# A change to a kernel

A Trainium2 kernel in raw Bass. Each change is traced through the code before it is run; then its result is given, and at the end why.

## The inputs

The reference program's inputs, by name, type and shape:

~~~text
x: float32 [6250, 256]
src: int32 [100000]
dst: int32 [100000]
edge_attr_2: float32 [100000, 2]
edge_weight: float32 [100000]
L0_gnn_W: float32 [256, 8, 32]
L0_gnn_att_src: float32 [8, 32]
L0_gnn_att_dst: float32 [8, 32]
L0_gnn_bias: float32 [256]
L1_gnn_W1: float32 [256, 512]
L1_gnn_b1: float32 [512]
L1_gnn_gamma1: float32 [512]
L1_gnn_beta1: float32 [512]
L1_gnn_W2: float32 [512, 256]
L1_gnn_b2: float32 [256]
L1_gnn_gamma2: float32 [256]
L1_gnn_beta2: float32 [256]
L2_gnn_W: float32 [256, 256]
L2_gnn_b: float32 [256]
L3_gnn_W_forward: float32 [64, 256]
L3_gnn_W_reverse: float32 [64, 256]
L3_gnn_attn_forward: float32 [1, 4, 64]
~~~

## The kernel

This version passes the check below. Parts that the changes do not touch are left out, as marked.

~~~python
from contextlib import ExitStack
import numpy as np
import concourse.bass as bass
from concourse import mybir
F32 = mybir.dt.float32
I32 = mybir.dt.int32
ALU = mybir.AluOpType
ACT = mybir.ActivationFunctionType
AXX = mybir.AxisListType.X
P = 128
NODES = 6250
EDGES = 100000
FEAT = 256
# ... lines 14 to 19 left out
STEPS = CHUNKS + NODE_TILES - 1
GROUP = 16
GROUPS = -(-STEPS // GROUP)
LOT = 7
LOTS = NODE_TILES // LOT
STEPS_PAD = GROUPS * GROUP
# ... lines 26 to 34 left out
ROW0 = FEAT + HEADS0
# ... lines 36 to 67 left out
        self.up = (sem, by)
# ... lines 69 to 78 left out
    def at(self, name, k=0):
        return self(k * len(self.names) + self.names.index(name))
    def done(self, name):
        assert self.names[self.given % len(self.names)] == name, (name, self.given)
        self.given += 1
        return self.up
# ... lines 85 to 87 left out
    def take(self, n):
        span = Span(self.sem, self.given, n, self.by)
        self.given += n * self.by
        return span
# ... lines 92 to 98 left out
def bcast(ap, axis, shape):
    return ap.unsqueeze(axis).to_broadcast(shape)
# ... lines 101 to 106 left out
class Dense:
    def __init__(self, signals, source, k_chunks, weights, width, ring, turn_banks, banks, ident):
        turned, kept, product = signals
        self.turned, self.kept, self.product = (s.take(NODE_TILES) for s in (turned, kept, product))
        self.source, self.k_chunks, self.weights, self.width = source, k_chunks, weights, width
# ... lines 112 to 127 left out
    def multiply(self, e, j, taken):
# ... lines 129 to 131 left out
        for k in range(self.k_chunks):
            t = e.matmul(self.out(j), self.ring[:, j % 2, k * P:(k + 1) * P], self.weights[:, k, :],
# ... lines 134 to 197 left out
def build(nc, io):
    ctx = ExitStack()
    with ctx:
        def sb(name, width, dt=F32, rows=P):
            return ctx.enter_context(nc.sbuf_tensor(name, [rows, width], dt))
        def signal(name, by=1):
            return Signal(ctx.enter_context(nc.semaphore(name)), by)
        def dram(name, shape, dt=F32):
            return nc.dram_tensor(name, shape, dt, kind="Internal").ap()
        reg_x = sb("reg_x", max(NODE_TILES * FEAT, 3 * GROUP * (ROW0 + 1)))
# ... lines 208 to 228 left out
        psum = [ctx.enter_context(nc.psum_tensor(f"bank{k}", [P, 512], F32)) for k in range(8)]
        tab_h0 = dram("tab_h0", [NODES_PAD, ROW0])
        tab_x1 = dram("tab_x1", [NODES_PAD, FEAT])
        tab_xs = dram("tab_xs", [NODES_PAD, FEAT])
        tab_h2 = dram("tab_h2", [NODES_PAD, FEAT])
        tab_x2 = dram("tab_x2", [NODES_PAD, FEAT])
        tab_h3 = dram("tab_h3", [NODES_PAD, ROW3])
        slot_dram = dram("slot_dram", [STEP_BLOCKS * P, 1], I32)
        x_sb = reg_x[:, 0:NODE_TILES * FEAT].rearrange("p (t f) -> p t f", f=FEAT)
        acc = reg_acc[:, :].rearrange("p (t f) -> p t f", f=ACC_W)
        sums = acc[:, :, 0:FEAT]
        eps_col = small[:, 440:441]
        rings_a = reg_b[:, 6700:6840]
        cells_a, cells_b = Cells(adst[:, 0:80], 8), Cells(adst[:, 80:160], 8)
        degree, root_degree = adst[:, 160:160 + NODE_TILES], adst[:, 220:220 + NODE_TILES]
        recip = reg_b[:, 7000:7000 + NODE_TILES * HEADS0].rearrange("p (t h) -> p t h", h=HEADS0)
        s_load = signal("loads", 16)
        s_ends = signal("ends_loaded", 16)
        s_rowload = signal("rows_loaded", 16)
        s_store = signal("stores", 16)
        s_edge_rows, s_edge_more = signal("edge_rows_loaded", 16), signal("edge_values_loaded", 16)
        s_xtile = [signal(f"x_tile{k}_loaded", 16) for k in range(XTILES)]
        s_normed = [signal(f"x_tile{k}_stored", 16) for k in range(XTILES)]
        s_close = {n: signal(f"{n}_close") for n in ("vector", "scalar")}
        s_shift = signal("pair_shifted")
        s_lot = [signal(f"x_lot{k}_loaded", 16) for k in range(LOTS)]
        s_stage = [signal(f"stage{k}_stored", 16) for k in range(3)]
        s_slot = [signal(f"arrival{k}", 16) for k in range(ARRIVALS)]
        s_landed = [signal(f"pass{k}_landed") for k in (1, 2, 3, 4)]
        s_free = signal("slot_free")
        s_group = [signal(f"group{k}_gathered", 16) for k in range(3)]
        v_order, p_order, a_order, t_order = (
            signal(f"{n}_order") for n in ("vector", "gpsimd", "scalar", "tensor"))
        s_turned, s_turned2 = signal("tile_turned"), signal("hidden_turned")
        s_kept, s_kept2 = signal("tile_kept"), signal("hidden_kept")
        s_product, s_product2 = signal("dense_product"), signal("dense_product2")
        s_taken, s_taken2 = signal("product_taken"), signal("product2_taken")
        s_row_turned, s_row_kept = signal("edge_row_turned"), signal("edge_row_kept")
        norm_a = [signal(f"norm_{n}") for n in ("stats", "moments", "root", "inverse", "shift", "scaled")]
        norm_b = [signal(f"norm2_{n}") for n in ("stats", "moments", "root", "inverse", "shift", "scaled")]
        s_hot, s_edge, s_added = signal("hot_made"), signal("edge_product"), signal("product_added")
# ... lines 270 to 275 stand in the diff
        s_degree, s_gamma, s_beta = signal("degree_scaled"), signal("gamma_scaled"), signal("beta_added")
        s_cleared, s_hidden = signal("sums_cleared"), signal("hidden_made")
        s_hid_in, s_hid_v = signal("hidden_root"), signal("hidden_normed")
        small_i = small[:, 0:P].bitcast(I32)
        part_i = small[:, P:P + 1].bitcast(I32)
        part = small[:, 130:131]
        group_i = small[:, 135:136].bitcast(I32)
        c_first, c_next, key = small[0:T, 444:445], small[0:T, 445:446], small[0:T, 448:449]
        up_and_next, cut_of, most_key, is_most = (small[0:T, a:b] for a, b in ((446, 448), (170, 172), (172, 173), (173, 174)))
        cut_at, turn_by = small[:, 174:176], small[:, 176:177]
        of_tile, place, ends_at, is_before, starts_at, group_of = (small[0:T, 180 + k:181 + k] for k in range(6))
        base_i = small[0:1, 186:187].bitcast(I32)
        tile_off_rank = small[0:T, 452:455]
        rank = tile_off_rank[:, 2:3]
        ranked_chunk, ranked_most = small[:, 456:456 + STEP_BLOCKS], small[:, 463:463 + STEP_BLOCKS]
        ranked_over, ranked_under = small[:, 470:470 + STEP_BLOCKS], small[:, 330:330 + STEP_BLOCKS]
        ranked_idx = small[:, 477:477 + STEP_BLOCKS].bitcast(I32)
        ranked_all = small[:, 484:484 + 3 * STEP_BLOCKS].rearrange("p (b k) -> p b k", k=3)
        ranked_node = small[:, 505:505 + STEP_BLOCKS]
        step_i = small[:, 144:144 + STEP_BLOCKS].bitcast(I32)
        step_no = small[:, 160:160 + STEP_BLOCKS]
        position = small[:, 340:340 + STEP_BLOCKS]
        ones_row = small[0:1, 200:200 + P]
        lap_i = small[:, 350:350 + STEP_BLOCKS].bitcast(I32)
        slot_of = small[:, 360:360 + STEP_BLOCKS]
        slot_i = small[:, 370:370 + STEP_BLOCKS].bitcast(I32)
        landed_of = small[:, 380:380 + STEP_BLOCKS]
        end_dst = reg_a[0:1, 800:800 + CHUNKS].bitcast(I32)
        end_tile = reg_a[0:1, 1600:1600 + CHUNKS].bitcast(I32)
        through_i = reg_a[0:1, 5700:5700 + POSITIONS].bitcast(I32)
        begun = reg_a[0:T, 3200:3200 + POSITIONS]
        adst_twice = reg_a[:, 4790:4790 + 2 * T * HEADS0]
        spare = scratch[:, 3 * GROUP * ROW3 + 7488 + STEPS_PAD:]
        WIDE = STEP_BLOCKS * P
        end_f = reg_a[0:1, 4000:4000 + CHUNKS]
        end_all = reg_a[0:T, 800:800 + CHUNKS]
        end_hits = reg_a[0:T, 1600:1600 + CHUNKS]
        key_diag, at_rank = (reg_a[0:T, 2400 + 50 * k:2400 + 50 * k + T] for k in range(2))
        ones_wide = reg_b[0:T, 3 * STEP_BLOCKS * P:3 * STEP_BLOCKS * P + P]
# ... lines 315 to 329 left out
        head_starts = reg_b[0:1, 4 * STEPS_PAD:4 * STEPS_PAD + GROUPS]
        carried = reg_b[:, 4 * STEPS_PAD + 64:4 * STEPS_PAD + 64 + GROUPS]
        counts = reg_acc[:, 0:2 * STEPS_PAD]
        ones_col = reg_acc[:, 2 * STEPS_PAD:2 * STEPS_PAD + 1]
        goes_on = reg_acc[0:1, 2000:2000 + GROUPS]
        going = reg_acc[0:1, 2100:2100 + GROUPS]
# ... lines 336 to 338 left out
        stage = [at[:, 0:LOT * ROW0].rearrange("p (t f) -> p t f", f=ROW0)
                 for at in (reg_b[:, 3520:], reg_b[:, 3520 + LOT * ROW0:], spare)]
        pre_p = p_order.named("iota part step line rest_clear")
        pre_v = v_order.named(
            "iota_row part ident step_no ones_row end_tile end_f ones_wide line prod_src w_src prod_dst w_dst "
# ... lines 344 to 379 left out
        def prep_gpsimd(e):
            e.iota(small_i, pattern=[[1, P]], base=0, channel_multiplier=0).then_inc(*pre_p.done("iota"))
            e.iota(part_i, pattern=[[0, 1]], base=0, channel_multiplier=1).then_inc(*pre_p.done("part"))
# ... lines 383 to 413 left out
        def prep_tensor(e):
# ... lines 415 to 419 left out
            for i in range(FLAGS + 7):
# ... lines 421 to 440 left out
                if i == 18:
# ... lines 442 to 444 left out
                    e.matmul(psum[7][0:1, 0:T], part[0:T, :], at_rank, start=True, stop=True)
# ... lines 446 to 467 left out
                if i == FLAGS + 6:
                    e.wait_ge(*pre_v.at("going_less"))
                    e.matmul(psum[4][:, 0:GROUPS], ones_row, going, start=True,
# ... lines 471 to 479 left out
        def step_flags(e, i):
# ... lines 481 to 512 left out
            if i == FLAGS + 6:
# ... lines 514 to 523 left out
                e.tensor_scalar(carried, psum[4][:, 0:GROUPS], part, None,
                                ALU.is_equal).then_inc(*pre_v.done("carried"))
        def score_weights(e, att_row, where, name):
            e.tensor_tensor(prod0, w0[:, :, 0:FEAT], bcast(att_row, 1, [P, 2, FEAT]),
# ... lines 528 to 531 left out
        def ranks(e, i):
# ... lines 533 to 537 left out
            if i == 3:
                e.wait_ge(*pre_v.at("ends"))
                e.tensor_scalar(end_hits, end_all, part[0:T, :], 0.0, ALU.is_lt, ALU.add,
# ... lines 541 to 543 left out
            if i == 4:
                e.wait_ge(*pre_v.at("first"))
                e.tensor_scalar(end_hits, end_all, part[0:T, :], 0.0, ALU.is_le, ALU.add,
# ... lines 547 to 554 left out
                e.scalar_tensor_tensor(out=key, in0=part[0:T, :], scalar=float(64 * T - 64 * RANKED + 1), in1=most_key,
                                       op0=ALU.mult, op1=ALU.add).then_inc(*pre_v.done("key"))
                e.scalar_tensor_tensor(out=up_and_next[:, 0:1], in0=c_next, scalar=2.0, in1=part[0:T, :], op0=ALU.add,
                                       op1=ALU.add)
                e.tensor_scalar(up_and_next[:, 1:2], part[0:T, :], 1.0, None,
# ... lines 560 to 569 left out
            if i == 6:
                e.wait_ge(*pre_t.at("cuts"))
                e.tensor_copy(cut_at, psum[7][:, 0:2]).then_inc(*pre_v.done("cut_at"))
                e.scalar_tensor_tensor(out=place, in0=c_first, scalar=1.0, in1=part[0:T, :], op0=ALU.add,
                                       op1=ALU.add).then_inc(*pre_v.done("place_part"))
                e.wait_ge(*pre_v.at("cut_at"))
                e.tensor_tensor(is_before, part[0:T, :], cut_at[0:T, 1:2], ALU.is_lt).then_inc(*pre_v.done("is_before"))
                e.tensor_tensor(rank, part[0:T, :], cut_at[0:T, 1:2], ALU.subtract).then_inc(*pre_v.done("rank_less"))
# ... lines 578 to 585 left out
                e.tensor_copy(tile_off_rank[:, 0:1], part[0:T, :]).then_inc(*pre_v.done("tile_off_a"))
# ... lines 587 to 668 left out
        def prep_vector(e):
            e.wait_ge(*pre_p.at("iota"))
            e.tensor_copy(iota_row[:, :], small_i).then_inc(*pre_v.done("iota_row"))
            e.wait_ge(*pre_p.at("part"))
            e.tensor_copy(part, part_i).then_inc(*pre_v.done("part"))
            e.wait_ge(*pre_v.at("part"))
            e.tensor_scalar(ident[:, :], iota_row[:, :], part, None, ALU.is_equal).then_inc(*pre_v.done("ident"))
# ... lines 676 to 689 left out
            for i in range(FLAGS + 7):
                if inside(i - 4, NODE_TILES):
# ... lines 692 to 695 left out
                    e.tensor_copy(stage[a % 3][:, j % LOT, :], dense0.out(j)[:, 0:ROW0])
                    e.tensor_copy(adst_twice.rearrange("p (k t h) -> p k t h", k=2, h=HEADS0)[:, :, j, :],
                                  bcast(dense0.out(j)[:, ROW0:ACC_W], 1, [P, 2, HEADS0])).then_inc(*h_taken.up)
# ... lines 699 to 724 left out
            e.wait_ge(*pre_t.at("carried"))
            e.wait_ge(*pre_rows.end)
            e.wait_ge(*src_loaded.end)
            for k in range(3):
                e.wait_ge(*stored[k].end)
        rank_regs = {}
        def load_ranks(e, name, t0):
            if name not in rank_regs:
                rank_regs[name] = [e.alloc_register(f"rank{k}") for k in range(2 * GROUP)]
            a = t0 % (2 * GROUP)
            e.load(rank_regs[name][a:a + GROUP], rank_row[0:1, t0:t0 + GROUP])
        slot_regs = {}
        def load_slots(e, name, t0):
            if name not in slot_regs:
                slot_regs[name] = ([e.alloc_register(f"slot{k}") for k in range(GROUP)],
                                   [e.alloc_register(f"part{k}") for k in range(2)])
            n = min(GROUP, STEPS_PAD - t0)
            e.load(slot_regs[name][0][0:n], slot_row[:, t0:t0 + n])
        def slot_rows(e, name, t, a, b):
            words, parts = slot_regs[name]
            e.reg_alu(parts[0], words[t % GROUP], PLACE_BITS, op=ALU.logical_shift_right)
            v = e.snap(parts[0], min_val=0, max_val=(SLOTS - 1) * FEAT)
            return scratch[:, bass.DynSlice(v + a if a else v, b - a)]
        def chunks_needed(e, name, t):
            words, parts = slot_regs[name]
            e.reg_alu(parts[1], words[t % GROUP], PLACES - 1, op=ALU.bitwise_and)
            return e.snap(parts[1], min_val=1, max_val=POSITIONS)
        end_regs = []
        def load_ends(e, c0, n):
            if not end_regs:
                end_regs.extend(e.alloc_register(f"end{k}") for k in range(ENDS_AT_ONCE + 1))
            e.load(end_regs[0:n], ends_row[0:1, c0:c0 + n])
        def steps_through(e, c):
            e.reg_alu(end_regs[ENDS_AT_ONCE], end_regs[c % ENDS_AT_ONCE], PLACES - 1, op=ALU.bitwise_and)
            return e.snap(end_regs[ENDS_AT_ONCE], min_val=1, max_val=STEPS)
        def rank_value(e, name, t):
            return e.snap(rank_regs[name][t % (2 * GROUP)], min_val=0, max_val=NODE_TILES - 1)
        def sums_of(e, i, a, b):
# ... lines 763 to 769 stand in the diff
        at_b = [4 * STEPS_PAD + 128]
        def cut(width, rows=P):
            at_b[0] += width
            return reg_b[0:rows, at_b[0] - width:at_b[0]]
        upright, turned3 = cut(3 * P), cut(3 * P)
        first, second = cut(2 * P), cut(2 * P)
        dst_part = cut(P)
        both = cut(2 * P)
        begin_col = cut(2)
        node_both = cut(2 * H)
        shrink0 = cut(H)
        step_masks, tails, states, begins = (cut(2 * P, rows=1) for _ in range(4))
# ... lines 782 to 787 stand in the diff
        bias0_load = s_load.take(1)
        bias0 = reg_w[:, 0:FEAT]
        x_tiles = reg_w[:, FEAT:(1 + XTILES) * FEAT].rearrange("p (s f) -> p s f", f=FEAT)
        c_stats, c_recip, c_moments = small[:, 0:6], small[:, 8:8 + HEADS0], (small[:, 16:18], small[:, 18:20])
        c_in, c_roots, c_inverse, c_off = small[:, 20:24], small[:, 24:28], small[:, 28:32], small[:, 32:34]
        x_tile = [s_xtile[k].take(len(range(k, T, XTILES))) for k in range(XTILES)]
        normed = [s_normed[k].take(len(range(k, T, XTILES))) for k in range(XTILES)]
        cl_v = s_close["vector"].named("den degree recip mean biased residual stats moments variance", T)
        cl_s = s_shift.named("inverse shift0 shift1", T // 2 + 1)
        cl_a = s_close["scalar"].named("roots scaled0 degree0 scaled1 degree1", T // 2 + 1)
        x1_stored = s_store.take(T)
        def closing(i):
            return [(k, i - LAST_OF_RANK[k] - LAG0 + 1) for k in range(T) if inside(i - LAST_OF_RANK[k] - LAG0, 8)]
        def rooting(i):
            ends = [(m, range(2 * m, min(2 * m + 2, T))) for m in range(T // 2 + 1)]
            return [(m, ks, i - LAST_OF_RANK[ks[-1]] - LAG0 - 7) for m, ks in ends
                    if inside(i - LAST_OF_RANK[ks[-1]] - LAG0 - 8, 8)]
        def closed_at(k, a, b):
            return acc[:, k, a:b]
        def close_vector(e, i):
            for k, n in closing(i):
                x = x_tiles[:, k % XTILES, :]
                if n == 1:
                    e.wait_ge(*added0(LAST_OF_RANK[k]))
                    e.tensor_scalar(c_recip, closed_at(k, FEAT, FEAT + H), 1e-16, None,
                                    ALU.add).then_inc(*cl_v.done("den"))
                    e.tensor_scalar(c_in[:, k % 2:k % 2 + 1], closed_at(k, FEAT + H, FEAT + H + 1), 1.0, None,
                                    ALU.add).then_inc(*cl_v.done("degree"))
                if n == 2:
                    e.wait_ge(*cl_v.at("den", k))
                    e.reciprocal(c_recip, c_recip).then_inc(*cl_v.done("recip"))
                if n == 3:
                    v = closed_at(k, 0, FEAT).rearrange("p (h d) -> p h d", h=H)
                    e.wait_ge(*cl_v.at("recip", k))
                    e.tensor_tensor(v, v, bcast(c_recip, 2, [P, H, D]), ALU.mult).then_inc(*cl_v.done("mean"))
                if n == 4:
                    v = closed_at(k, 0, FEAT)
                    e.wait_ge(*cl_v.at("mean", k))
                    e.wait_ge(*bias0_load.end)
# ... lines 827 to 834 left out
                    e.bn_stats(c_stats, x).then_inc(*cl_v.done("stats"))
                if n == 7:
                    e.wait_ge(*cl_v.at("stats", k))
                    e.bn_aggr(c_moments[k % 2], c_stats).then_inc(*cl_v.done("moments"))
                if n == 8:
                    e.wait_ge(*cl_v.at("moments", k))
                    e.tensor_scalar(c_in[:, 2 + k % 2:3 + k % 2], c_moments[k % 2][:, 1:2], LN_EPS, None,
                                    ALU.add).then_inc(*cl_v.done("variance"))
            for m, ks, n in rooting(i):
                if n == 4:
                    if m:
                        e.wait_ge(*cl_a.at("degree1", m - 1))
                    e.wait_ge(*cl_a.at("roots", m))
                    e.reciprocal(c_inverse, c_roots).then_inc(*cl_s.done("inverse"))
                if n == 5:
                    e.wait_ge(*cl_s.at("inverse", m))
                    for k in ks:
                        e.scalar_tensor_tensor(
                            out=c_off[:, k % 2:k % 2 + 1], in0=c_moments[k % 2][:, 0:1], scalar=-1.0,
                            in1=c_inverse[:, 2 + k % 2:3 + k % 2], op0=ALU.mult,
                            op1=ALU.mult).then_inc(*cl_s.done(f"shift{k % 2}"))
        def close_scalar(e, i):
            for m, ks, n in rooting(i):
                if n == 1:
                    e.wait_ge(*cl_v.at("variance", ks[-1]))
                    e.activation(c_roots, c_in, ACT.Sqrt).then_inc(*cl_a.done("roots"))
                if n >= 6 and n - 6 < len(ks):
                    k = ks[n - 6]
                    x, c = x_tiles[:, k % XTILES, :], k % 2
                    e.wait_ge(*cl_s.at(f"shift{c}", m))
                    e.activation(x, x, ACT.Identity, scale=c_inverse[:, 2 + c:3 + c],
                                 bias=c_off[:, c:c + 1]).then_inc(*cl_a.done(f"scaled{c}"))
                    e.wait_ge(*cl_a.at(f"scaled{c}", m))
                    e.mul(closed_at(k, 0, FEAT), x, c_inverse[:, c:c + 1]).then_inc(*cl_a.done(f"degree{c}"))
        got0 = [s_group[k].take(S * len(range(k, GROUPS, 3))) for k in range(3)]
        ch_v = s_chain["vector"].named(
            "capped first over_in back_states states level_in level_out second_up second node bent_node larger below_node "
            "part_added larger_added shrink_less bent shrink below", GROUPS)
        ch_t = s_chain["tensor"].named(
            "turned3 hots0 hots1 dst0 tails hots2 dst1 hots3 begins dst2 dst3 larger", GROUPS)
        ch_a = s_chain["scalar"].named(
            "upright hot0 kept3 hot1 kept_hot0 step_masks hot2 kept_tails kept_hot1 hot3 begins kept_hot2 kept_hot3 "
            "begin_col part shrink weights", GROUPS)
        far0 = s_far.take(STEPS_PAD)
        weighted0 = s_weighted.take(STEPS_PAD)
        product0, added0 = s_edge.take(STEPS_PAD), s_added.take(STEPS_PAD)
        scaled0, denscaled0 = s_scaled.take(GROUPS - 1), s_denscaled.take(GROUPS - 1)
        def group0(g):
            return rows0[:, g % 3 * S:(g % 3 + 1) * S, :], slice(g * S, (g + 1) * S)
        def group0_landed(g):
            return got0[g % 3](S * (g // 3 + 1) - 1)
        def heads_gpsimd(e):
            for k in range(3):
                e.wait_ge(*stored[k].end)
            e.wait_ge(*dense0.product.end)
            e.wait_ge(*row_kept(STEP_BLOCKS - 1))
            for t in range(STEPS_PAD):
                if t >= 3 * S:
                    e.wait_ge(*product0(t - 3 * S))
                e.indirect_dma_start(
                    rows0[:, t % (3 * S), 0:ROW0], None, tab_h0,
                    bass.IndirectOffsetOnAxis(ap=src_idx[:, t:t + 1], axis=0)).then_inc(*got0[t // S % 3].up)
            for k in range(3):
                e.wait_ge(*got0[k].end)
            e.wait_ge(*h0_v.at("src_at"))
            e.tensor_copy(src_idx[:, 0:POSITIONS], src_at_i).then_inc(*h0_p.done("src_idx"))
        def heads_sync(e):
            prep_over(e)
            e.dma_start(reg_w[:, 0:FEAT], io["bias0"].partition_broadcast(P)).then_inc(*bias0_load.up)
            regs = [e.alloc_register(f"closed{k}") for k in range(XTILES)]
            def rows(table, k):
                v = e.snap(regs[k % XTILES], min_val=0, max_val=T - 1)
                return table.rearrange("(t p) f -> p t f", p=P)[:, bass.DynSlice(v, 1), :]
            def load_tile(k):
                if k >= XTILES:
                    e.wait_ge(*normed[k % XTILES](k // XTILES - 1))
                e.load(regs[k % XTILES], closed_row[0:1, k:k + 1])
                e.dma_start(x_tiles[:, k % XTILES:k % XTILES + 1, :], rows(io["x"], k)).then_inc(*x_tile[k % XTILES].up)
            for k in range(XTILES):
                load_tile(k)
            for k in range(T):
                if k == T - 1:
                    heads_over(e)
                e.wait_ge(*cl_a.at(f"degree{k % 2}", k // 2))
                e.dma_start(node_rows(tab_x1, k, k + 1), acc[:, k:k + 1, 0:FEAT]).then_inc(*x1_stored.up)
# ... lines 920 to 922 left out
        def chain_scalar(e, g, k, ahead):
            _, cols = group0(g)
            def hot(c):
# ... lines 926 to 928 left out
                for t in range(g * S + 4 * c, g * S + 4 * c + 4):
                    e.activation(hots0[:, t % (2 * S), :], iota_row[:, :], ACT.Abs, scale=-1.0,
                                 bias=dst_loc[:, t:t + 1]).then_inc(*far0.up)
                e.wait_ge(*far0(g * S + 4 * c + 3))
                e.activation(hots0[:, a:a + 4, :], hots0[:, a:a + 4, :], ACT.Relu, scale=-1.0,
                             bias=1.0).then_inc(*ch_a.done(f"hot{c}"))
            def keep_hot(c):
                e.wait_ge(*ch_t.at(f"hots{c}", g))
                if c >= 2:
                    e.wait_ge(*ch_t.at(f"dst{c - 2}", g))
                elif g:
                    e.wait_ge(*ch_t.at(f"dst{c + 2}", g - 1))
                e.copy(hots_t[:, c % 2, :], bank_t[c % 2][:, :]).then_inc(*ch_a.done(f"kept_hot{c}"))
            if ahead:
                if k == 0:
                    if g:
                        e.wait_ge(*ch_t.at("turned3", g - 1))
                    e.copy(upright[:, 0:2 * P].rearrange("p (k s h) -> p k s h", k=2, h=H),
                           bcast(masks[:, :, cols], 3, [P, 2, S, H])).then_inc(*ch_a.done("upright"))
                if k in (0, 2, 4, 5):
                    hot((0, 2, 4, 5).index(k))
                if k == 3:
                    if g:
                        e.wait_ge(*ch_v.at("level_out", g - 1))
                    e.copy(step_masks.rearrange("p (k h s) -> p k h s", k=2, h=H),
                           bcast(run_masks[:, :, cols], 2, [1, 2, H, S])).then_inc(*ch_a.done("step_masks"))
                if k == 8:
                    e.wait_ge(*ch_t.at("begins", g))
                    e.copy(begin_col, bank_c[:, 256:258]).then_inc(*ch_a.done("begin_col"))
                if k == 10:
                    e.wait_ge(*ch_t.at("dst3", g))
                    if g:
                        e.wait_ge(*ch_v.at("larger_added", g - 1))
                    e.copy(dst_part, bank_d[:, 0:S * H]).then_inc(*ch_a.done("part"))
                if k == 11:
                    e.wait_ge(*ch_v.at("below_node", g))
                    e.activation(shrink0, shrink0, ACT.Exp).then_inc(*ch_a.done("shrink"))
                if k == 14:
                    e.wait_ge(*ch_v.at("below", g))
                    e.wait_ge(*h0_v.at("ones"))
                    e.activation(group0(g)[0][:, :, FEAT:ROW0], both[:, 0:P].rearrange("p (s h) -> p s h", h=H),
                                 ACT.Exp).then_inc(*ch_a.done("weights"))
                return
            if k == 1:
                e.wait_ge(*ch_t.at("turned3", g))
                if g:
                    e.wait_ge(*ch_v.at("second", g - 1))
                e.copy(turned3, bank_3[:, 0:3 * P]).then_inc(*ch_a.done("kept3"))
            if k == 2:
                keep_hot(0)
            if k == 4:
                e.wait_ge(*ch_t.at("tails", g))
                e.copy(tails.rearrange("p (k h s) -> p k h s", k=2, h=H),
                       bank_c[0:1, 0:2 * P].rearrange("p (k s h) -> p k h s", k=2,
                                                      h=H)).then_inc(*ch_a.done("kept_tails"))
                keep_hot(1)
            if k == 6:
                st = states.rearrange("p (k h s) -> p k s h", k=2, h=H)
                be = begins.rearrange("p (k s h) -> p k s h", k=2, h=H)
                e.wait_ge(*ch_v.at("states", g))
                e.copy(be[:, 0, 1:S, :], st[:, 0, 0:S - 1, :])
                e.copy(be[:, 1, 0:S - 1, :], st[:, 1, 1:S, :])
                e.copy(be[:, 0, 0, :], level[:, g % 2, 0:H]).then_inc(*ch_a.done("begins"))
                keep_hot(2)
            if k == 7:
                keep_hot(3)
        def chain_tensor(e, g, k, ahead):
            def turn_hots(c):
                e.wait_ge(*ch_a.at(f"hot{c}", g))
                if c >= 2:
                    e.wait_ge(*ch_a.at(f"kept_hot{c - 2}", g))
                elif g:
                    e.wait_ge(*ch_a.at(f"kept_hot{c + 2}", g - 1))
                for n in range(4):
                    t = e.transpose(bank_t[c % 2][:, n * P:(n + 1) * P], hots0[:, (g * S + 4 * c + n) % (2 * S), :],
                                    ident[:, :])
                t.then_inc(*ch_t.done(f"hots{c}"))
            def dst_scores(c):
                if c == 0:
                    load_ranks(e, "tensor", g * S)
                    if g:
                        e.wait_ge(*ch_a.at("part", g - 1))
                e.wait_ge(*ch_a.at(f"kept_hot{c}", g))
                for n in range(4):
                    t = g * S + 4 * c + n
                    m = e.matmul(bank_d[:, t % S * H:(t % S + 1) * H], hots_t[:, c % 2, n * P:(n + 1) * P],
                                 adst[:, bass.DynSlice(rank_value(e, "tensor", t) * H, H)], start=True, stop=True)
                m.then_inc(*ch_t.done(f"dst{c}"))
            if ahead:
                if k == 1:
                    e.wait_ge(*ch_a.at("upright", g))
# ... lines 1020 to 1041 left out
            if k == 7:
                e.wait_ge(*ch_a.at("begins", g))
# ... lines 1044 to 1047 left out
                e.matmul(bank_c[:, 264:264 + 2 * H], ones_row, level[:, g % 2, :], start=True,
# ... lines 1049 to 1054 left out
        def chain_vector(e, g, k):
            block, cols = group0(g)
            back = slice(None, None, -1)
            if k == 0:
                e.wait_ge(*group0_landed(g))
                e.tensor_tensor(upright[:, 2 * P:3 * P].rearrange("p (s h) -> p s h", h=H), block[:, :, FEAT:ROW0],
                                bcast(cap[:, cols], 2, [P, S, H]), ALU.min).then_inc(*ch_v.done("capped"))
            if k == 3:
                e.wait_ge(*ch_a.at("kept3", g))
# ... lines 1064 to 1067 left out
            if k == 6:
                ft = tails[:, 0:P].rearrange("p (h s) -> p h s", h=H)[:, :, 0]
                e.wait_ge(*ch_a.at("kept_tails", g))
# ... lines 1071 to 1074 left out
                e.scalar_tensor_tensor(out=ft, in0=level[:, g % 2, 0:H], scalar=head_starts[:, g:g + 1], in1=ft,
                                       op0=ALU.add, op1=ALU.max).then_inc(*ch_v.done("over_in"))
                e.wait_ge(*ch_a.at("step_masks", g))
# ... lines 1078 to 1083 left out
                st = states.rearrange("p (k h s) -> p k s h", k=2, h=H)
                e.wait_ge(*ch_v.at("states", g))
                e.tensor_tensor(level[:, g % 2, H:2 * H], level[:, g % 2, 0:H], st[:, 1, 0, :],
                                ALU.max).then_inc(*ch_v.done("level_in"))
                e.tensor_copy(level[:, (g + 1) % 2, 0:H], st[:, 0, S - 1, :]).then_inc(*ch_v.done("level_out"))
            if k == 11:
                e.wait_ge(*ch_a.at("begin_col", g))
                e.tensor_tensor_scan(second[:, 0:P], turned3[:, 0:P], turned3[:, 2 * P:3 * P], begin_col[:, 0:1],
                                     ALU.add, ALU.max).then_inc(*ch_v.done("second_up"))
                e.tensor_tensor_scan(second[:, P:2 * P][:, back], turned3[:, P:2 * P][:, back],
                                     turned3[:, 2 * P:3 * P][:, back], begin_col[:, 1:2], ALU.add,
# ... lines 1095 to 1097 left out
                e.tensor_tensor(node_both.rearrange("p (k h) -> p k h", k=2),
                                bank_c[:, 264:264 + 2 * H].rearrange("p (k h) -> p k h", k=2),
                                bcast(adst[:, bass.DynSlice(v * H, H)], 1, [P, 2, H]),
# ... lines 1101 to 1107 left out
                e.tensor_tensor(shrink0, node_both[:, 0:H], node_both[:, H:2 * H],
                                ALU.subtract).then_inc(*ch_v.done("below_node"))
            if k == 13:
                e.wait_ge(*ch_a.at("part", g))
                e.tensor_tensor(both[:, 0:P], upright[:, 2 * P:3 * P], dst_part,
                                ALU.add).then_inc(*ch_v.done("part_added"))
                e.wait_ge(*ch_t.at("larger", g))
                e.tensor_tensor(both[:, P:2 * P], bank_c[:, 3 * P:4 * P], dst_part,
                                ALU.add).then_inc(*ch_v.done("larger_added"))
                e.wait_ge(*ch_a.at("shrink", g))
# ... lines 1118 to 1120 left out
                leaky(e, both).then_inc(*ch_v.done("bent"))
                e.wait_ge(*ch_v.at("shrink_less", g))
                e.tensor_scalar(shrink0, shrink0, 1.0, None, ALU.add).then_inc(*ch_v.done("shrink"))
            if k == 14:
                e.wait_ge(*ch_v.at("bent", g))
                e.tensor_tensor(both[:, 0:P], both[:, 0:P], both[:, P:2 * P],
                                ALU.subtract).then_inc(*ch_v.done("below"))
        def heads_scalar(e):
# ... lines 1129 to 1132 left out
            for g in range(1, GROUPS):
# ... lines 1134 to 1137 left out
            for i in range((GROUPS - 1) * S, STEPS_PAD + LAG0 + 16):
                close_scalar(e, i)
        def heads_tensor(e):
            prep_over(e)
            for k in range(S):
                chain_tensor(e, 0, k, True)
                chain_tensor(e, 0, k, False)
            for i in range(STEPS_PAD):
                g, k = i // S, i % S
                if g + 1 < GROUPS:
                    chain_tensor(e, g + 1, k, True)
                e.wait_ge(*weighted0(i))
                if i >= BANKS0:
                    e.wait_ge(*added0(i - BANKS0))
                e.matmul(psum[i % BANKS0][:, 0:W0_ROW], hots0[:, i % (2 * S), :], rows0[:, i % (3 * S), :], start=True,
                         stop=True).then_inc(*product0.up)
                if g + 1 < GROUPS:
                    chain_tensor(e, g + 1, k, False)
        def heads_vector(e):
            prep_over(e)
            e.memset(level[:, 0, :], LOW).then_inc(*h0_v.done("level"))
            e.memset(begins, LOW).then_inc(*h0_v.done("begins"))
            e.memset(rows0[:, :, ROW0:W0_ROW], 1.0).then_inc(*h0_v.done("ones"))
            def add(i):
                g = i // S
                if i % S == 0 and g:
                    e.wait_ge(*ch_v.at("shrink", g))
                    e.wait_ge(*added0(i - 1))
                    v = sums_of(e, i, 0, FEAT).rearrange("p (h d) -> p h d", h=H)
                    e.tensor_tensor(v, v, bcast(shrink0, 2, [P, H, D]), ALU.mult).then_inc(*scaled0.up)
                    v = sums_of(e, i, FEAT, FEAT + H)
                    e.tensor_tensor(v, v, shrink0, ALU.mult).then_inc(*denscaled0.up)
                    e.wait_ge(*denscaled0(g - 1))
                e.wait_ge(*product0(i))
                if i % S:
                    e.wait_ge(*added0(i - 1))
                v = sums_of(e, i, 0, W0_ROW)
                e.tensor_tensor(v, v, psum[i % BANKS0][:, 0:W0_ROW], ALU.add).then_inc(*added0.up)
            e.wait_ge(*pre_p.at("rest_clear"))
            e.memset(reg_acc[:, 0:at_rest], 0.0).then_inc(*h0_v.done("clear"))
            e.tensor_scalar(src_at, src_at_i, turn_by, None, ALU.add).then_inc(*h0_v.done("src_less"))
            e.wait_ge(*h0_v.at("src_less"))
            e.tensor_scalar(src_below, src_at, 0.0, float(NODES_PAD), ALU.is_lt,
# ... lines 1181 to 1199 stand in the diff
                close_vector(e, i)
        def heads_over(e):
            e.wait_ge(*added0.end)
            e.wait_ge(*bias0_load.end)
        m0_v = v_order.named("degree dinv degree_eps")
        m0_a = a_order.named("degree_root")
        def close0_vector(e):
            heads_over(e)
            e.tensor_scalar(degree, acc[:, :, FEAT + HEADS0], 1.0, None, ALU.add).then_inc(*m0_v.done("degree"))
            e.wait_ge(*m0_a.at("degree_root"))
            e.reciprocal(dinv[:, :], root_degree).then_inc(*m0_v.done("dinv"))
            e.tensor_scalar(degree, degree, LN_EPS, None, ALU.mult).then_inc(*m0_v.done("degree_eps"))
        def close0_scalar(e):
            heads_over(e)
            e.wait_ge(*m0_v.at("degree"))
            e.activation(root_degree, degree, ACT.Sqrt).then_inc(*m0_a.done("degree_root"))
        ring_rows = scratch[:, 0:SLOTS * FEAT].rearrange("p (s f) -> p s f", f=FEAT)
        ring_hots = scratch[:, SLOTS * FEAT:SLOTS * FEAT + HOTS * P].rearrange("p (s f) -> p s f", f=P)
        class EdgePass:
            def __init__(self, table, weighted, landed, banks):
                self.table, self.weighted, self.banks = table, weighted, banks
                self.landed = landed
                self.landed_n = landed.take(POSITIONS)
                self.got = [s_slot[k].take(len(range(k, POSITIONS, ARRIVALS))) for k in range(ARRIVALS)]
                self.product, self.added = s_edge.take(RANKED), s_added.take(RANKED)
                if weighted:
                    self.hot = s_hot.take(RANKED)
                else:
                    self.far, self.hot4 = s_far.take(RANKED), s_hot4.take(-(-RANKED // 4))
            def gpsimd(self, e):
                for j in range(POSITIONS):
                    if j >= AHEAD:
                        e.wait_ge(*self.product(j - AHEAD))
                    e.indirect_dma_start(
                        ring_rows[:, j % SLOTS, :], None, self.table,
                        bass.IndirectOffsetOnAxis(ap=src_idx[:, j:j + 1], axis=0)).then_inc(*self.got[j % ARRIVALS].up)
            def sync(self, e, table, taken, stored, at):
                done = 0
                for j in range(POSITIONS + 1):
# ... lines 1239 to 1612 left out
        tops = adst[:, 0:GROUPS * HEADS3].rearrange("p (g h) -> p g h", h=HEADS3)
        top, shrink3 = adst[:, 210:210 + HEADS3], adst[:, 216:216 + HEADS3]
        run_top = adst[0:HEADS3, 220:220 + GROUPS + 1]
        diag = adst[0:HEADS3, 280:280 + HEADS3]
        ones4, ones_group = small[0:HEADS3, 0:P], small[0:GROUPS, 0:P]
        group_hot = reg_w[0:GROUPS, 2208:2208 + T]
        tops_t = reg_w[0:GROUPS, 2208 + T:2208 + T + HEADS3]
        picks = reg_w[0:GROUPS, 3340:3340 + T * HEADS3].rearrange("p (t h) -> p t h", h=HEADS3)
# ... lines 1621 to 1631 left out
        cm_v = s_chain["vector"].named("bent top all_top so_far diag kept below shrink moved", GROUPS)
        cm_t = s_chain["tensor"].named("top all", GROUPS)
        cm_a = s_chain["scalar"].named("weights shrink", GROUPS)
# ... lines 1635 to 1638 left out
        scaled_3 = s_scaled.take(GROUPS - 1)
# ... lines 1640 to 1661 left out
        def mix_tensor(e):
# ... lines 1663 to 1671 left out
            def factors(i):
                if i == FACTOR_AT:
                    e.wait_ge(*cm_v.at("kept", GROUPS - 1))
                    e.transpose(top_bank[0:GROUPS, 360:360 + HEADS3], run_top[:, 1:GROUPS + 1],
                                ident[0:HEADS3, 0:HEADS3]).then_inc(*m3_t.done("tops_turned"))
                if i == FACTOR_AT + 4:
                    e.wait_ge(*m3_v.at("picks"))
                    e.matmul(top_bank[:, 300:300 + T * HEADS3], ones_group, reg_w[0:GROUPS, 3340:3340 + T * HEADS3],
                             start=True, stop=True).then_inc(*m3_t.done("picked"))
            e.wait_ge(*m3_v.at("one"))
            e.matmul(top_bank[0:GROUPS, 300:300 + T], ones_row[:, 0:GROUPS], group_row[:, :], start=True,
# ... lines 1683 to 1685 left out
            for i in range(STEPS_PAD):
                g, k = i // GROUP, i % GROUP
                if g + 1 < GROUPS:
# ... lines 1689 to 1696 left out
        def mix_scalar(e):
            close3_over(e)
            def weights(g):
                wf = raw3[:, g % 2].rearrange("p t h -> p (t h)")
                e.wait_ge(*cm_v.at("shrink", g))
                e.activation(wf, wf, ACT.Exp).then_inc(*cm_a.done("weights"))
                e.activation(shrink3, shrink3, ACT.Exp).then_inc(*cm_a.done("shrink"))
# ... lines 1704 to 1712 left out
            def turn_about(i):
                if i % GROUP == 0:
                    load_slots(e, "scalar", i)
                row, needed = slot_rows(e, "scalar", i, SIDE3, ROW3), chunks_needed(e, "scalar", i)
# ... lines 1717 to 1719 left out
                e.mul(reverse[:, i % 4, :], row, attr1[:, i:i + 1]).then_inc(*reversed3.up)
# ... lines 1721 to 1724 left out
            weights(0)
            for i in range(STEPS_PAD):
                g, k = i // GROUP, i % GROUP
                if i == FACTOR_AT + 8:
                    e.wait_ge(*m3_v.at("below"))
                    e.activation(factor, factor, ACT.Exp).then_inc(*m3_a.done("factor"))
                if k == GROUP - 1 and g + 1 < GROUPS:
                    weights(g + 1)
# ... lines 1733 to 1736 left out
        def mix_vector(e):
# ... lines 1738 to 1742 left out
            e.tensor_scalar(group_hot, top_bank[0:GROUPS, 300:300 + T], part[0:GROUPS, :], None,
# ... lines 1744 to 1746 left out
            def chain(g, k):
# ... lines 1748 to 1768 left out
                if k == 14:
# ... lines 1770 to 1772 left out
                    e.tensor_tensor(w, w, bcast(tops[:, g, :], 1, G3), ALU.subtract).then_inc(*cm_v.done("below"))
                    e.tensor_tensor(shrink3, tops[:, max(g - 1, 0), :], tops[:, g, :],
                                    ALU.subtract).then_inc(*cm_v.done("shrink"))
                if k == 15:
                    e.wait_ge(*cm_a.at("weights", g))
                    e.tensor_copy(weight3[:, g % 2], w).then_inc(*cm_v.done("moved"))
            def mix(i):
                if i % GROUP == 0:
                    load_slots(e, "vector", i)
                row = slot_rows(e, "vector", i, 0, SIDE3)
                e.wait_ge(*reversed3(i))
                e.scalar_tensor_tensor(out=messages[:, i % MESSAGES, 0:SIDE3], in0=row, scalar=attr0[:, i:i + 1],
                                       in1=reverse[:, i % 4, :], op0=ALU.mult, op1=ALU.add).then_inc(*mixed3.up)
            def add(i):
# ... lines 1787 to 1790 left out
                if i % GROUP == 0 and g:
                    heads = v.rearrange("p (h d) -> p h d", h=HEADS3)
                    e.wait_ge(*cm_a.at("shrink", g))
                    e.wait_ge(*added3(i - 1))
                    e.tensor_tensor(heads, heads, bcast(shrink3, 2, [P, HEADS3, HEAD3]), ALU.mult).then_inc(*scaled_3.up)
# ... lines 1796 to 1800 left out
            def factors(i):
                if i == FACTOR_AT + 2:
                    e.wait_ge(*m3_t.at("tops_turned"))
                    e.tensor_copy(tops_t, top_bank[0:GROUPS, 360:360 + HEADS3]).then_inc(*m3_v.done("tops_turned"))
                    e.wait_ge(*m3_v.at("tops_turned"))
                    e.wait_ge(*m3_v.at("group_hot"))
                    e.tensor_tensor(picks, bcast(group_hot, 2, [GROUPS, T, HEADS3]), bcast(tops_t, 1, [GROUPS, T, HEADS3]),
                                    ALU.mult).then_inc(*m3_v.done("picks"))
                if i == FACTOR_AT + 6:
                    e.wait_ge(*m3_t.at("picked"))
                    e.tensor_tensor(factor, factor_bank, bcast(tops[:, GROUPS - 1, :], 1, [P, T, HEADS3]),
# ... lines 1812 to 1818 left out
            for i in range(STEPS_PAD):
                g, k = i // GROUP, i % GROUP
                factors(i)
                if i % 2 == 0:
                    m = i % MESSAGES
                    e.wait_ge(*mixed3(i + 1))
                    e.wait_ge(*cm_v.at("moved", g))
                    if i >= 4:
                        e.wait_ge(*product3(i - 3))
                    e.tensor_tensor(scaled3[:, i % 4:i % 4 + 2, :].rearrange("p s (h d) -> p s h d", h=HEADS3),
                                    bcast(messages[:, m:m + 2, HEADS3:SIDE3 + 1], 2, [P, 2, HEADS3, HEAD3]),
                                    bcast(weight3[:, g % 2, k:k + 2, :], 3, [P, 2, HEADS3, HEAD3]),
# ... lines 1831 to 1833 left out
                if g + 1 < GROUPS:
# ... lines 1835 to 1852 left out
        def close4_vector(e):
# ... lines 1854 to 1863 left out
            for i in range(LOTS + 3):
                if inside(i, LOTS):
                    v = lot3(sums3, i)
                    e.tensor_tensor(v, v, bcast(lot(factor, i), 3, [P, LOT, HEADS3, OUT3]), ALU.mult).then_inc(*mean3.up)
# ... lines 1868 to 1986 left out
~~~

## The check

Each version is built for the chip and then run in the instruction-level simulator with its race detector on. The run must end, and the outputs must be finite and agree with the reference within bounds. A version can fail by a data race, a semaphore race, a deadlock, NaN or inf, wrong values, a read of memory that it has not written, or a refusal by the build. The simulator fills memory that was never written with NaN and refuses most reads of bytes that still belong to an earlier tile.

## Change 1, to the kernel above

~~~diff
--- before.py
+++ after.py
@@ -270,6 +270,7 @@
         s_weighted, s_scaled = signal("rows_weighted"), signal("sums_scaled")
         s_denscaled = signal("denominators_scaled")
         s_chain = {n: signal(f"{n}_chain") for n in ("vector", "tensor", "scalar")}
+        s_moved = signal("weights_moved")
         s_far, s_hot4 = signal("distance_made"), signal("four_hots_made")
         s_mixed, s_reverse = signal("message_mixed"), signal("reverse_scaled")
         s_mean, s_bias, s_residual = signal("mean_made"), signal("bias_added"), signal("residual_added")
@@ -763,7 +764,8 @@
             return reg_acc[:, bass.DynSlice(rank_value(e, "vector", i) * ACC_W + a, b - a)]
         S, H, D = GROUP, HEADS0, HEAD0_DIM
         W0_ROW = FEAT + H + 1
-        BANKS0, LAG0 = 4, 3
+        BANKS0, LAG0 = 3, 3
+        weights0 = psum[BANKS0][:, 0:2 * S * H].rearrange("p (g s h) -> p g s h", g=2, h=H)
         rows0 = reg_x[:, 0:3 * S * W0_ROW].rearrange("p (s f) -> p s f", f=W0_ROW)
         hots0 = reg_a[:, 0:2 * S * P].rearrange("p (s f) -> p s f", f=P)
         hots_t = reg_a[:, 2 * S * P:2 * S * P + 1024].rearrange("p (s f) -> p s f", s=2)
@@ -782,6 +784,7 @@
         assert at_b[0] <= 7488
         level = small[0:1, 400:400 + 4 * H].rearrange("p (k f) -> p k f", k=2)
         bank_t, bank_3, bank_d, bank_c = (psum[4], psum[5]), psum[6][:, 0:3 * P], psum[6][:, 3 * P:4 * P], psum[7]
+        moved0 = s_moved.take(GROUPS)
         h0_v = v_order.named("level begins ones clear src_less src_below src_at")
         h0_p = p_order.named("src_idx")
         src_below = reg_w[:, 1280:1280 + POSITIONS]
@@ -1181,19 +1184,26 @@
                             ALU.mult).then_inc(*h0_v.done("src_below"))
             e.wait_ge(*h0_v.at("src_below"))
             e.tensor_tensor(src_at_i, src_at, src_below, ALU.add).then_inc(*h0_v.done("src_at"))
+            def move_weights(g):
+                e.wait_ge(*ch_a.at("weights", g))
+                if g >= 2:
+                    e.wait_ge(*weighted0((g - 1) * S - 1))
+                e.tensor_copy(weights0[:, g % 2], group0(g)[0][:, :, FEAT:ROW0]).then_inc(*moved0.up)
             for k in range(S):
                 chain_vector(e, 0, k)
+            move_weights(0)
             for i in range(STEPS_PAD):
                 g, k = i // S, i % S
-                row = rows0[:, i % (3 * S), :]
-                v = row[:, 0:FEAT].rearrange("p (h d) -> p h d", h=H)
-                e.wait_ge(*ch_a.at("weights", g))
-                e.tensor_tensor(v, v, bcast(row[:, FEAT:ROW0], 2, [P, H, D]), ALU.mult).then_inc(*weighted0.up)
+                v = rows0[:, i % (3 * S), 0:FEAT].rearrange("p (h d) -> p h d", h=H)
+                e.wait_ge(*moved0(g))
+                e.tensor_tensor(v, v, bcast(weights0[:, g % 2, k, :], 2, [P, H, D]), ALU.mult).then_inc(*weighted0.up)
                 if g + 1 < GROUPS:
                     chain_vector(e, g + 1, k)
                 if i >= LAG0:
                     add(i - LAG0)
                 close_vector(e, i)
+                if k == S - 1 and g + 1 < GROUPS:
+                    move_weights(g + 1)
             for i in range(STEPS_PAD, STEPS_PAD + LAG0 + 16):
                 if i < STEPS_PAD + LAG0:
                     add(i - LAG0)
~~~

### Trace

1. The diff in order.
- A new semaphore `s_moved`, count step 1.
- `BANKS0` goes from 4 to 3 with `LAG0` still 3, so products rotate over `psum[0..2]`. `weights0` is a view of `psum[3]`, columns 0 to 2*S*H.
- `moved0 = s_moved.take(GROUPS)`.
- `move_weights(g)` copies the weight columns of a group from `rows0` to one half of `weights0`.
- In the step loop, the multiply takes its weights from `weights0` and waits for `moved0(g)`. `move_weights(g + 1)` closes each group except the last.

2. Shapes and legality. `both[:, 0:P]` is viewed as "p (s h)" with S = 16, so H = 8. `weights0` covers 256 fp32 columns, 1 KiB of a 2 KiB bank, viewed as [P, 2, 16, 8]. The copy is [P, 16, 8] on both sides. The multiply reads `bcast(weights0[:, g % 2, k, :], 2, [P, H, D])`, and its other input is in SBUF. The Trainium skill's page on PSUM lets VectorE write 4-byte dtypes and take at most one tensor input from PSUM. The copy writes fp32, and the multiply has exactly one PSUM input. Both are legal.

3. Count of `moved0`. `move_weights(0)` gives 1. Trips i = 15, 31, ... with g + 1 < GROUPS give one each. The total is GROUPS, which matches the take. The number of steps is at least 782 chunks plus 48, so there are dozens of groups. `moved0(0)` waits for 1 and `moved0(1)` for 2. Only the vector queue increments this semaphore, and its increments are in sequence.

4. Is the copied data complete? `move_weights(g)` starts with `e.wait_ge(*ch_a.at("weights", g))`, the increment on the ScalarE Exp that writes `group0(g)[0][:, :, FEAT:ROW0]`. The multiply used to hold this wait itself. It now waits for `moved0(g)`, whose copy sits behind the old wait on the same queue. The multiply also needs the gathered features. `chain_vector(e, g, 0)` waits for `group0_landed(g)` on that same queue before any step of the group: before the loop for group 0, at trips 0 of the preceding group for the rest. The read-after-write through PSUM on VectorE has the explicit semaphore that the Trainium skill's page on VectorE asks for.

5. Does a copy overwrite weights still in use? Group 0 uses half 0, group 1 half 1, group 2 half 0. The copy for group 2 runs at the end of trip 31 and waits for `weighted0((2 - 1) * 16 - 1)` = `weighted0(15)`, the last multiply of group 0. For group 3 it is `weighted0(31)`, the last of group 1, issued at trip 31 while this copy comes at trip 47. The last copy follows the same rule. For g = 0 and 1 there is no earlier reader of the half.

6. Do the gathers overwrite `rows0` columns before the copy has read them? Gather t waits for `product0(t - 48)`. That product waits for `weighted0(t - 48)`, which waits for `moved0` of its group. So every slot of group 0 is copied before gather 48 can begin. The matmul's own read of FEAT:ROW0 and of the ones column is covered too: ones, then the Exp, then moved, then weighted, then the product.

7. Who else touches bank 3? The chain uses `psum[4]`, `psum[5]`, `psum[6]` and `psum[7]`. Products use `psum[i % 3]`, that is 0, 1, 2. Before this phase, `prep_over` stands at the head of `heads_vector`; its printed waits include `pre_t.at("carried")`, and the dense results are taken by VectorE itself. After the phase, TensorE has itself waited for `weighted0(STEPS_PAD - 1)`, so all VectorE reads of bank 3 precede any later matmul on that queue. Same-bank activity during the phase is VectorE alone, so no collision arises there.

8. Product bank reuse. Matmul i = 3 writes bank 0 and waits for `added0(0)`, the read of bank 0 by `add(0)`. Matmul 19 writes bank 1 and waits for `added0(16)`, which read 16 % 3 = 1. The last one waits for `added0(STEPS_PAD - 4)`. The distance 3 equals the ring size, so reuse is ordered.

9. Does the shorter ring close a cycle? At trip i, VectorE issues weighted(i), then `chain_vector(g + 1, k)`, then `add(i - 3)`. Matmul i now needs `added0(i - 3)`, from the same VectorE trip, after the chain part. At trip 3, weighted(3) is free of matmul 3, `add(0)` needs product 0, and matmul 3 follows. At trip 20, `add(17)` needs product 17, which needed `added0(14)` of trip 17. The basic loop advances with no slack lost to a cycle. A cycle would need `chain_vector(e, g + 1, k)` to wait for TensorE work placed after matmul i, meaning `chain_tensor(e, g + 1, k, False)` of the same k or a later chain part.

10. Those chain parts one at a time.
- k = 3 needs "kept3", copied at ScalarE k = 1 from "turned3", whose TensorE part begins at ahead k = 1.
- k = 6 needs "kept_tails" of ScalarE k = 4. The TensorE "tails" line is left out, but ScalarE waits for it at k = 4, two places earlier.
- k = 11 needs "begin_col" of ScalarE k = 8, from TensorE "begins" after k = 7. Matmul 7 of the group needs only the add of VectorE trip 7, so this is met well before trip 11.
- k = 13 needs "part" (ScalarE k = 10, after "dst3") and "larger". The trip of "larger" is among the left-out lines. It must follow "second" of VectorE k = 11. At TensorE k = 12 it would need only the add of VectorE trip 12, which is free. A place after matmul 13 would close a cycle, and no printed line puts it there.

11. The new wait at the end of trip 15. `move_weights(g + 1)` waits for ScalarE k = 14, which needs "below" from VectorE k = 14, already issued. The old code met the same wait at the top of the next trip with no VectorE work in between, so nothing ScalarE needs has been moved behind it. `close_scalar` waits for "variance", made one trip earlier (LAST + 10 against LAST + 11), so it does not stall ahead of that Exp.

12. Weighing. Data, slot reuse, bank ownership and counts all close. The riskiest new access is the copy into a half of `psum[3]` that multiplies two groups back have read, closed by `e.wait_ge(*weighted0((g - 1) * S - 1))`. The remaining doubt is a hang through the left-out place of "larger", combined with matmul i waiting for `added0(i - 3)`. The printed lines do not show such a cycle, so the forecast is a pass.

Verdict before the run: it passes the check (chance of passing: 86 in 100).

### Result

The version passed the check. It also gave the right result on a Trainium2 chip.

## Why change 1 passed

A near version failed with a data race:

~~~text
PsumBankConflict: PSUM bank conflict (core 0): Activation WRITE(bank3) and the earlier DVE READ(bank3) both use PSUM bank 3, partitions 0-31, and nothing orders them: the earlier instruction is DVE instruction #331 and engine Activation is only synchronized with DVE instructions through #329.
Prior Instruction I-54029 : DVE TensorTensor wait:S[scalar_chain]>=18 out=[dt.float32@reg_x_set+3975:[[12720, 128], [1, 256]]] in=[dt.float32@reg_x_set+3975:[[12720, 128], [1, 256]], dt.float32@bank3_set+120:[[512, 128], [1, 8], [0, 32]]] op=AluOpType.mult  update:S[rows_weighted]++1
[cut]
~~~

From that version to this one (the hunks that bear on the fault; 2 others are left out):

~~~diff
--- before.py
+++ after.py
@@ -876,5 +878,5 @@
         ch_a = s_chain["scalar"].named(
             "upright hot0 kept3 hot1 kept_hot0 step_masks hot2 kept_tails kept_hot1 hot3 begins kept_hot2 kept_hot3 "
-            "begin_col part shrink weights moved", GROUPS)
+            "begin_col part shrink weights", GROUPS)
         far0 = s_far.take(STEPS_PAD)
         weighted0 = s_weighted.take(STEPS_PAD)
@@ -970,8 +972,4 @@
                     e.activation(group0(g)[0][:, :, FEAT:ROW0], both[:, 0:P].rearrange("p (s h) -> p s h", h=H),
                                  ACT.Exp).then_inc(*ch_a.done("weights"))
-                    if g >= 2:
-                        e.wait_ge(*weighted0((g - 1) * S - 1))
-                    e.activation(weights0[:, g % 2], both[:, 0:P].rearrange("p (s h) -> p s h", h=H),
-                                 ACT.Exp).then_inc(*ch_a.done("moved"))
                 return
             if k == 1:
@@ -1187,10 +1185,16 @@
             e.wait_ge(*h0_v.at("src_below"))
             e.tensor_tensor(src_at_i, src_at, src_below, ALU.add).then_inc(*h0_v.done("src_at"))
+            def move_weights(g):
+                e.wait_ge(*ch_a.at("weights", g))
+                if g >= 2:
+                    e.wait_ge(*weighted0((g - 1) * S - 1))
+                e.tensor_copy(weights0[:, g % 2], group0(g)[0][:, :, FEAT:ROW0]).then_inc(*moved0.up)
             for k in range(S):
                 chain_vector(e, 0, k)
+            move_weights(0)
             for i in range(STEPS_PAD):
                 g, k = i // S, i % S
                 v = rows0[:, i % (3 * S), 0:FEAT].rearrange("p (h d) -> p h d", h=H)
-                e.wait_ge(*ch_a.at("moved", g))
+                e.wait_ge(*moved0(g))
                 e.tensor_tensor(v, v, bcast(weights0[:, g % 2, k, :], 2, [P, H, D]), ALU.mult).then_inc(*weighted0.up)
                 if g + 1 < GROUPS:
@@ -1199,4 +1203,6 @@
                     add(i - LAG0)
                 close_vector(e, i)
+                if k == S - 1 and g + 1 < GROUPS:
+                    move_weights(g + 1)
             for i in range(STEPS_PAD, STEPS_PAD + LAG0 + 16):
                 if i < STEPS_PAD + LAG0:
~~~

The easiest place to break is bank 3, which holds both halves of `weights0`. Separate halves order the bytes but not the bank. The Trainium skill's PSUM page says any two different engines on one bank and 32-partition quadrant collide, even at disjoint columns. The simulator applies this as `PsumBankConflict`.

In the near version, ScalarE wrote the halves, while VectorE's multiplies read them. The reported read waits for `scalar_chain>=18`, the count of the eighteenth name, `moved`, in group 0. Its offset 120 is 15 × 8, so it is step 15, in half 0. The ScalarE write is likely the group 1 copy, which waits for no `weighted0` because of `if g >= 2`. Even for g >= 2, `weighted0((g - 1) * S - 1)` covers group g - 2 only, and multiplies of group g - 1 may still be reading the bank.

Here `e.tensor_copy(weights0[:, g % 2], group0(g)[0][:, :, FEAT:ROW0])` runs on VectorE, the engine that reads the bank, and is issued after the last multiply of the preceding group. `BANKS0 = 3` keeps products in banks 0 to 2. No second engine is on bank 3 in the step loop. `e.wait_ge(*moved0(g))` orders the copy before its readers.

The trace in hindsight. The forecast was right. Step 7 decided it: bank 3 is touched by "VectorE alone" during the phase. Step 12 names the half reuse and its `weighted0((g - 1) * S - 1)` wait as the main risk, yet the near version had that same wait and still failed, so the wait alone does not protect the bank. Step 7 on the phase boundary rests partly on the left-out head of `prep_over`. Step 10 rests on the left-out places of "tails" and "larger". The pass settles for the simulator the doubt about a hang through the shorter product ring, and the correct chip run shows that it ended there too.

To carry over. When a buffer moves into a PSUM bank as two halves, check which engines write and read the whole bank, since a wait that protects one half does not keep two engines apart on the other.
